# A change to a kernel

A Trainium2 kernel in raw Bass. Each change is traced through the code before it is run; then its result is given, and at the end why.

## The inputs

From the reference program:

~~~python
kernel_name = 'mk_macaron_d2_jaxref_r8_0a67de'
~~~

The reference program's inputs, by name, type and shape:

~~~text
L0_attn_hidden_states: float32 [16, 256, 256]
L0_attn_Wq: float32 [256, 1024]
L0_attn_Wk: float32 [256, 1024]
L0_attn_Wv: float32 [256, 2048]
L0_attn_Wg: float32 [256, 2048]
L0_attn_Ws: float32 [256, 1024]
L0_attn_Wo: float32 [2048, 256]
L0_attn_g_norm_weight: float32 [128]
L0_ffn_gate_w: float32 [64, 256]
L0_ffn_w_gate: float32 [64, 256, 128]
L0_ffn_w_up: float32 [64, 256, 128]
L0_ffn_w_down: float32 [64, 128, 256]
L1_attn_Wi: float32 [256, 256]
L1_attn_Wf: float32 [256, 256]
L1_attn_Wg: float32 [256, 256]
L1_attn_Wo: float32 [256, 256]
L1_attn_gnorm_w: float32 [256]
L1_ffn_lut: float32 [16]
L1_ffn_gate_idx: int32 [688, 256]
L1_ffn_up_idx: int32 [688, 256]
L1_ffn_down_idx: int32 [256, 688]
~~~

## The kernel

This version passes the check below. Parts that the changes do not touch are left out, as marked.

~~~python
import itertools
from contextlib import ExitStack
import concourse.bass as bass
from concourse import mybir
F32 = mybir.dt.float32
F32R = mybir.dt.float32r
U32 = mybir.dt.uint32
I32 = mybir.dt.int32
ALU = mybir.AluOpType
ACT = mybir.ActivationFunctionType
AX = mybir.AxisListType
P = 128
D = 256
DC = D // P
B, T = 16, 256
NTOK = B * T
NTILE = NTOK // P
E, F, CAP = 64, 128, 128
H, DK, DV, M = 16, 64, 128, 64
INTER = 688
NLUT = 16
FT = -(-INTER // P)
# ... lines 23 to 25 left out
PIECE = 2048
# ... lines 27 to 37 left out
    def sb(self, name, shape, dt=F32):
        return self.ctx.enter_context(self.nc.sbuf_tensor(self.tag + name, shape, dt))
# ... lines 40 to 62 left out
def constants(nc, mem):
    c = {
        "ident": mem.sb("ident", [P, P]),
        "causal": mem.sb("causal", [P, 3, P]),
# ... lines 67 to 76 left out
    with nc.Block(no_gpsimd_drain=True) as block:
        @block.gpsimd
        def _(pool):
# ... lines 80 to 91 left out
            for k in range(4):
                own = slice(32 * k, 32 * k + 32)
# ... lines 94 to 110 left out
def moe_router(nc, cst, tag, past, x_src, gate_w, rows, fresh, slot_tok, counts, behind=()):
# ... lines 112 to 115 left out
    S = 3
    ZFIRST = 5
    NG = E // 4
    NB = 6
    TRIPLES = (range(0, 3), range(3, 6), range(6, 8), range(8, 11), range(11, 14), range(14, 16))
    with ExitStack() as ctx:
        mem = Mem(nc, ctx, tag)
# ... lines 123 to 133 left out
        lnT = mem.sb("lnT", [P, 2, DC, 2 * P])
        lg = mem.sb("lg", [P, 2, 2, 2, E])
        mx = mem.sb("mx", [P, 2, 4, 8])
        below = mem.sb("below", [P, 2, 4, E])
# ... lines 138 to 153 left out
        bank = [mem.ps(f"bank{k}", [P, 512]) for k in range(NB)]
# ... lines 155 to 164 left out
        top, below_ok, exps, den_ok, rden_ok, weights = (
# ... lines 166 to 205 left out
        with nc.Block(no_gpsimd_drain=True) as block:
# ... lines 207 to 324 left out
            def _(dve):
# ... lines 326 to 334 left out
                def choose(j):
# ... lines 336 to 345 left out
                    nc.vector.tensor_tensor(out=below[:, j % 2, :, :], in0=lg[:, j % 2, :, :, :].rearrange("p u h e -> p (u h) e"),
                                            in1=mx[:, j % 2, :, 0].unsqueeze(2).to_broadcast([P, 4, E]), op=ALU.subtract).then_inc(below_ok, 1)
# ... lines 348 to 359 left out
                for j in range(NJ):
# ... lines 361 to 369 left out
                    for u in range(2):
                        dve.wait_ge(maskT[u], j + 1)
                        at = slice((2 * j + u) * P, (2 * j + u + 1) * P)
                        nc.vector.tensor_tensor_scan(cum[:, at], cst["causal"][:, 1, :], psM[u][:, :], 0.0,
                                                     ALU.mult, ALU.add).then_inc(keyed[u], 1)
# ... lines 375 to 380 left out
                for half in range(2):
                    own = slice(half * (NG // 2), (half + 1) * (NG // 2))
# ... lines 383 to 386 left out
                    for g in range(own.start, own.stop):
                        nc.vector.scalar_tensor_tensor(out=holds[:, g, :], in0=cst["slot_row"][:, :], scalar=passed[:, g:g + 1],
                                                       in1=reached[:, g, :], op0=ALU.is_lt, op1=ALU.mult).then_inc(holds_ok, 1)
# ... lines 390 to 405 left out
                for signed in (by_four[:, 0:split, 1], by_four[:, :, 3]):
                    nc.vector.tensor_scalar(signed, signed, 0.5, float(P // 2), ALU.mult, ALU.add).then_inc(halved, 1)
                nc.vector.tensor_scalar(fill[:, :], tbase[:, :], 0.0, cst["slot_pad"][:, 0:1], ALU.is_equal, ALU.mult).then_inc(filled, 1)
# ... lines 409 to 416 left out
            def _(pe):
                def turn(j):
                    for u in range(2):
# ... lines 420 to 422 left out
                        for h in range(2):
                            for c in range(DC):
                                nc.tensor.transpose(psT[u][:, c, h * P:(h + 1) * P], row[:, j, u, h, c * P:(c + 1) * P],
                                                    cst["ident"][:, :]).then_inc(turned[u], 1)
# ... lines 427 to 438 left out
                        nc.tensor.transpose(psF[:, :], cst["ident"][:, :], cst["ident"][:, :])
                pe.wait_ge(gw_here, 16)
                for c in range(DC):
                    nc.tensor.transpose(psG[:, c, :], gw_in[:, c * P:(c + 1) * P], cst["ident"][0:E, 0:E]).then_inc(gw_turned, 1)
# ... lines 443 to 448 left out
                for j in range(NJ):
                    for u in range(2):
# ... lines 451 to 453 left out
                        nc.tensor.transpose(psM[u][:, :], chosen[:, u, :, :].rearrange("p h e -> p (h e)"),
                                            cst["ident"][:, :]).then_inc(maskT[u], 1)
# ... lines 456 to 463 left out
                nc.tensor.matmul(psG[:, 0, 0:NG], cst["earlier"][:, :], local[:, :, P - 1], start=True, stop=True).then_inc(lo_ps, 1)
                for u in range(2):
                    pe.wait_ge(keyed[u], NJ)
                for k in range(4 * len(TRIPLES)):
# ... lines 468 to 472 left out
                    own = slice(32 * e4, 32 * e4 + 32)
# ... lines 474 to 480 left out
def moe_experts(nc, cst, tag, past, rows, w_gate, w_up, w_down, slot_tok, stream_a, stream_b, pool_dma, run, wide=None, scales_here=None, turns=None):
    U = 8
    V = 8
    W = 4
    AHEAD = 6
    with ExitStack() as ctx:
        mem = Mem(nc, ctx, tag)
# ... lines 488 to 523 left out
        def half_of(h):
            piece = pieces[h // 2]
            at = slice((h % 2) * (PIECE // 2), (h % 2 + 1) * (PIECE // 2))
# ... lines 527 to 529 left out
        with nc.Block(no_gpsimd_drain=True) as block:
# ... lines 531 to 565 left out
            def _(pe):
                def rows_turned(e):
# ... lines 568 to 571 left out
                    for c in range(DC):
                        nc.tensor.transpose(psX[u][:, c, :], xg[:, e % U, c * P:(c + 1) * P], cst["ident"][:, :]).then_inc(turned[u], 1)
# ... lines 574 to 590 left out
                def turn_group(k):
# ... lines 592 to 595 left out
                    at = 0
                    for src in srcs:
                        rows, cols = src.shape
                        mm = nc.tensor.transpose(psW[k % 2][0:cols, at:at + rows], src, cst["ident"][0:rows, 0:rows])
# ... lines 600 to 647 left out
            def _(dve):
# ... lines 649 to 657 left out
                def weighted(e):
# ... lines 659 to 662 left out
                    nc.vector.tensor_scalar(y[:, e % W, :], psY[u][:, :], xg[:, k, D + e:D + e + 1], 0.5, ALU.mult, ALU.mult).then_inc(y_ok[u], 1)
# ... lines 664 to 671 left out
                for e in range(E):
# ... lines 673 to 676 left out
                    nc.vector.tensor_tensor(out=hT[:, u, :], in0=psH[u][:, 1, :], in1=sil[:, u, :],
                                            op=ALU.mult).then_inc(gated[u], 1)
# ... lines 679 to 696 left out
def attention(nc, cst, w, tag, past, stream_a, stream_b, x_out, second, zero_row, indices, looked_up):
    HQ = 4
    QPB = H // HQ
    TT = T // P
    NH = HQ // 2
    N = QPB * B
    with ExitStack() as ctx:
        mem = Mem(nc, ctx, tag)
        xab = mem.sb("xab", [P, 2, TT, D])
        xs, ln = xab[:, 0, :, :], xab[:, 1, :, :]
# ... lines 707 to 709 left out
        ve = mem.sb("ve", [P, TT])
        rstd = mem.sb("rstd", [P, TT])
        lnT = mem.sb("lnT", [P, 2, DC, T], F32R)
        qT = mem.sb("qT", [P, NH, T])
        kT = mem.sb("kT", [P, NH, T])
        em = mem.sb("em", [P, TT, HQ * M])
        emT = mem.sb("emT", [P, NH, T])
# ... lines 717 to 726 stand in the diff
        sm = mem.sb("sm", [P, TT * HQ])
        es = mem.sb("es", [P, TT * HQ])
        pzT = mem.sb("pzT", [P, NH, T])
        ss = mem.sb("ss", [P, TT * HQ])
        ms = mem.sb("ms", [P, TT * HQ])
        orstd = mem.sb("orstd", [P, TT, HQ])
        o1 = mem.sb("o1", [P, TT, HQ * DV])
        o2 = o1
        oT = mem.sb("oT", [P, 2, HQ, T], F32R)
        index = mem.sb("index", [P, 3, LCOL], I32)
        pick = mem.sb("pick", [P, 3, LCOL])
        found = mem.sb("found", [P, 3, LCOL])
        psA = [mem.ps(f"psA{k}", [P, 512]) for k in range(2)]
# ... lines 740 to 756 stand in the diff
        bv = stream_b[0:NTOK, :].rearrange("(b t p) d -> b p t d", t=TT, p=P)
        ov = x_out[0:NTOK, :].rearrange("(b t p) d -> b p t d", t=TT, p=P)
        def over_slots(stat):
            return stat[:, :].unsqueeze(2).to_broadcast([P, TT * HQ, M])
        def flat(a):
            return a.rearrange("p a b -> p (a b)")
        def of_parity(p, heads):
            return heads.rearrange("p (s q v) -> p s q v", q=2, v=DV)[:, :, p, :]
        def read_out(p):
            return psD[:, p, :].rearrange("p (s v) -> p s v", v=DV)
        with nc.Block(no_gpsimd_drain=True) as block:
            @block.sync
            def _(sp):
# ... lines 770 to 782 left out
                def store(b):
                    sp.wait_ge(acc_ok, QPB * b + QPB)
# ... lines 785 to 787 left out
                for b in range(B):
                    if b + 1 < B:
                        load(b + 1)
                    for t in range(TT):
                        at = (TT * b + t) * P
                        sp.dma_start(second[at:at + P, :], zero_row).then_inc(zeroed, 16)
# ... lines 794 to 799 left out
                sp.wait_ge(x_out_done, 16 * B)
                sp.wait_ge(looked_out, 48 * B)
                sp.wait_ge(zeroed, 16 * (NTILE + 2))
            @block.gpsimd
            def _(pool):
# ... lines 805 to 807 left out
                def rstd_of_stream(b):
# ... lines 809 to 811 left out
                    nc.gpsimd.tensor_tensor(out=rstd[:, :], in0=ve[:, :], in1=cst["minus_half"][:, 0:TT], op=ALU.pow).then_inc(rstd_ok, 1)
# ... lines 813 to 817 left out
                def look_up(b, codes):
                    for c in codes:
                        if c == 0:
# ... lines 821 to 824 left out
                            nc.gpsimd.tensor_scalar(found[:, :, :], index[:, :, :], 0.0, w["lut"][:, 0:1],
                                                    ALU.is_equal, ALU.mult).then_inc(looked, 1)
                        else:
                            pool.wait_ge(looked, NLUT * b + c)
                            nc.gpsimd.tensor_scalar(pick[:, :, :], index[:, :, :], float(c), w["lut"][:, c:c + 1],
                                                    ALU.is_equal, ALU.mult).then_inc(picked, 1)
# ... lines 831 to 837 left out
                for n in range(N):
                    b, q = divmod(n, QPB)
                    more = b + 1 < B
# ... lines 841 to 847 left out
                    nc.gpsimd.tensor_tensor(out=flat(orstd[:, :, :]), in0=ms[:, :], in1=cst["minus_half"][:, 0:TT * HQ], op=ALU.pow).then_inc(orstd_ok, 1)
                    pool.wait_ge(orstd_ok, n + 1)
                    pool.wait_ge(o1_ok, TT * n + TT)
                    for a in range(NH):
                        part = o1[:, :, :].rearrange("p t (h v) -> p t h v", v=DV)[:, :, 2 * a:2 * a + 2, :]
                        nc.gpsimd.tensor_tensor(out=part, in0=part, in1=orstd[:, :, 2 * a:2 * a + 2].unsqueeze(3).to_broadcast([P, TT, 2, DV]),
                                                op=ALU.mult).then_inc(o2_ok, 1)
            @block.scalar
            def _(act):
                def copy(out, in_, done, scale=1.0):
                    nc.scalar.activation(out, in_, ACT.Copy, scale=scale).then_inc(done, 1)
                def high_of_stream(b):
# ... lines 860 to 866 stand in the diff
                def query(m):
                    act.wait_ge(q_ps, m + 1)
                    copy(flat(qT[:, :, :]), psA[1 - m % 2], q_ok, scale=DK ** -0.5)
                def key(m):
                    act.wait_ge(k_ps, m + 1)
                    copy(flat(kT[:, :, :]), psA[m % 2], k_ok)
                def exp_s(m):
                    act.wait_ge(sc_ok, m + 1)
                    nc.scalar.activation(em[:, :, :], em[:, :, :], ACT.Exp).then_inc(em_ok, 1)
                def turned_exps(m):
                    act.wait_ge(scan_ok, NH * m + NH)
                    if m > 0:
                        act.wait_ge(bt_ps, 2 * m)
                    copy(flat(emT[:, :, :]), psC[1], et_ok)
# ... lines 881 to 886 stand in the diff
                    act.wait_ge(g_ps, TT * m + t + 1)
                    nc.scalar.activation(tg[:, t, :], psA[(1 - m % 2) if t == 0 else m % 2], ACT.Tanh, scale=0.5).then_inc(th_ok, 1)
                def high_of_output(n):
                    for a in range(NH):
                        act.wait_ge(ot_ps, NH * n + a + 1)
                        copy(oT[:, 0, 2 * a:2 * a + 2, :].rearrange("p a t -> p (a t)"), psD[:, a, :], oth_ok)
                high_of_stream(0)
                value(0, 0)
                exp_s(0)
# ... lines 896 to 901 stand in the diff
                for n in range(N):
                    ahead = n + 1 < N
                    if ahead:
                        value(n + 1, 0)
                    state_copy(n)
                    if ahead:
                        exp_s(n + 1)
                        value(n + 1, 1)
                    act.wait_ge(sub_ok, n + 1)
                    nc.scalar.activation(ez, ez, ACT.Exp).then_inc(pe_ok, 1)
                    if ahead:
                        query(n + 1)
                    if n > 0:
# ... lines 915 to 932 stand in the diff
                def moments_of_stream(b):
                    dve.wait_ge(xs_ok, b + 1)
                    for t in range(TT):
                        nc.vector.bn_stats(bs[:, t, :], xs[:, t, :]).then_inc(stats, 1)
                    dve.wait_ge(stats, TT * b + TT)
                    for t in range(TT):
                        nc.vector.bn_aggr(mv[:, t, :], bs[:, t, :]).then_inc(moments, 1)
                def normalise_stream(b):
                    dve.wait_ge(rstd_ok, b + 1)
                    for t in range(TT):
                        nc.vector.tensor_scalar(ln[:, t, :], xs[:, t, :], mv[:, t, 0:1], rstd[:, t:t + 1],
# ... lines 944 to 950 stand in the diff
                        dve.wait_ge(oth_ok, NH * n + a + 1)
                        nc.vector.tensor_tensor(out=oT[:, 1, 2 * a:2 * a + 2, :].rearrange("p a t -> p (a t)"), in0=psD[:, a, :],
                                                in1=oT[:, 0, 2 * a:2 * a + 2, :].rearrange("p a t -> p (a t)"),
                                                op=ALU.subtract).then_inc(otl_ok, 1)
                def add_output(n):
                    dve.wait_ge(out_ps, n + 1)
                    dve.wait_ge(xacc_ok, n // QPB + 1)
                    if n > 0:
                        dve.wait_ge(acc_ok, n)
                    nc.vector.tensor_tensor(out=xacc[:, :, :].rearrange("p t d -> p (t d)"), in0=psC[0],
                                            in1=xacc[:, :, :].rearrange("p t d -> p (t d)"), op=ALU.add).then_inc(acc_ok, 1)
# ... lines 962 to 977 stand in the diff
                                                   op0=ALU.add, op1=ALU.mult).then_inc(tg_ok, 1)
                def gated_output(n, p):
                    nc.vector.tensor_tensor(out=of_parity(p, flat(o1[:, :, :])), in0=read_out(p), in1=of_parity(p, flat(tg[:, :, :])),
                                            op=ALU.mult).then_inc(o1_ok, 1)
                def running_sum(m, a):
                    dve.wait_ge(et_ps, m + 1)
                    part = psC[1][:, a * T:(a + 1) * T]
                    nc.vector.tensor_tensor_scan(rz[:, a, :], cst["causal"][:, 1, 0:1].to_broadcast([P, T]), part, 0.0, ALU.mult, ALU.add).then_inc(scan_ok, 1)
                def invert(m, a):
                    dve.wait_ge(scan_ok, NH * m + a + 1)
                    nc.vector.reciprocal(rz[:, a, :], rz[:, a, :]).then_inc(rz_ok, 1)
                def squares(n):
                    dve.wait_ge(sq_ok, TT * n + TT)
                    nc.vector.reduce_sum(ss[:, :], sq.rearrange("p (s v) -> p s v", v=DV), axis=AX.X).then_inc(ss_ok, 1)
                    dve.wait_ge(ss_ok, n + 1)
                    dve.wait_ge(es_ok, n + 1)
                    nc.vector.scalar_tensor_tensor(out=ms[:, :], in0=ss[:, :], scalar=4.0 / DV, in1=es[:, :],
                                                   op0=ALU.mult, op1=ALU.add).then_inc(ms_ok, 1)
                moments_of_stream(0)
                normalise_stream(0)
                low_of_stream(0)
                clip(0)
                for a in range(NH):
# ... lines 1001 to 1009 stand in the diff
                    dve.wait_ge(ok_ps, n + 1)
                    dve.wait_ge(rz_ok, NH * n + NH)
                    nc.vector.tensor_tensor(out=flat(okn), in0=psC[0], in1=flat(rz[:, :, :]), op=ALU.mult).then_inc(okn_ok, 1)
                    if ahead:
                        clip(n + 1)
                    dve.wait_ge(okb_ps, n + 1)
                    nc.vector.reduce_max(mxs[:, :], psC[1].rearrange("p (s m) -> p s m", m=M), axis=AX.X).then_inc(mx_ok, 1)
                    dve.wait_ge(mx_ok, n + 1)
                    nc.vector.tensor_tensor(out=ez, in0=psC[1].rearrange("p (s m) -> p s m", m=M), in1=over_slots(mxs),
                                            op=ALU.subtract).then_inc(sub_ok, 1)
                    dve.wait_ge(pe_ok, n + 1)
                    nc.vector.reduce_sum(sm[:, :], ez, axis=AX.X).then_inc(sm_ok, 1)
                    dve.wait_ge(sm_ok, n + 1)
                    nc.vector.scalar_tensor_tensor(out=es[:, :], in0=sm[:, :], scalar=4.0 * EPS, in1=sm[:, :],
                                                   op0=ALU.mult, op1=ALU.mult).then_inc(es_ok, 1)
                    if q == 2 and b + 1 < B:
                        normalise_stream(b + 1)
                    if q == 1 and b + 1 < B:
                        moments_of_stream(b + 1)
                    dve.wait_ge(ezt_ps, n + 1)
                    nc.vector.tensor_tensor(out=flat(pzT[:, :, :]), in0=psC[0], in1=flat(rz[:, :, :]), op=ALU.mult).then_inc(pzt_ok, 1)
                    if n > 0:
# ... lines 1032 to 1045 stand in the diff
                    gated_output(n, 0)
# ... lines 1047 to 1056 stand in the diff
            @block.tensor
            def _(pe):
                ident = cst["ident"][:, :]
# ... lines 1060 to 1069 stand in the diff
                    for c in range(DC):
                        mm = split_matmul(nc, dst, [lnT[:, part, c, t * P:(t + 1) * P] for part in range(2)],
                                          [w[name][part][:, c, at_col:at_col + width] for part in range(2)],
                                          c == 0, c == DC - 1)
                    if ready is not None:
                        mm.then_inc(ready, 1)
                def project_turned(name, dst, m, ready):
                    for a in range(NH):
                        col = (m % QPB * NH + a) * 2 * DK
                        for c in range(DC):
                            mm = split_matmul(nc, dst[:, a * T:(a + 1) * T], [w[name][part][:, c, col:col + 2 * DK] for part in range(2)],
                                              [lnT[:, part, c, :] for part in range(2)], c == 0, c == DC - 1)
                    mm.then_inc(ready, 1)
                def value(m, t):
                    if t == 0:
                        pe.wait_ge(lnTl_ok, m // QPB + 1)
                        if m > 0:
                            pe.wait_ge(tg_ok, TT * m - 1)
                    else:
                        pe.wait_ge(v_ok, TT * m + 1)
                    project("v", psA[m % 2], m, t, HQ * DV, v_ps)
                def slots(m):
                    if m > 0:
                        pe.wait_ge(tg_ok, TT * m)
                    bank = psA[1 - m % 2]
                    project("s", bank[:, 0:HQ * M], m, 0, HQ * M, None)
                    project("s", bank[:, HQ * M:2 * HQ * M], m, 1, HQ * M, s_ps)
                def query(m):
                    pe.wait_ge(sc_ok, m + 1)
                    project_turned("q", psA[1 - m % 2], m, q_ps)
                def key(m):
# ... lines 1101 to 1110 stand in the diff
                    for t in range(TT):
# ... lines 1112 to 1131 stand in the diff
                            h, r = 2 * a + p, p * M
                            mm = nc.tensor.matmul(psS[r:r + M, a * DV:(a + 1) * DV], em[:, 0, h * M:(h + 1) * M],
                                                  v[:, n % 2, 0, h * DV:(h + 1) * DV], start=True, stop=True)
                    mm.then_inc(st_ps, 1)
                def scores_b(n):
# ... lines 1137 to 1168 stand in the diff
                    pe.wait_ge(et_ok, n + 1)
                    for t in range(TT):
                        for a in range(NH):
                            mm = nc.tensor.transpose(psC[1][:, t * HQ * M + a * P:t * HQ * M + (a + 1) * P], okn[:, a, t * P:(t + 1) * P], ident)
                    mm.then_inc(okb_ps, 1)
                def turn_weights(n):
                    pe.wait_ge(pe_ok, n + 1)
                    for t in range(TT):
                        for a in range(NH):
                            mm = nc.tensor.transpose(psC[0][:, a * T + t * P:a * T + (t + 1) * P],
# ... lines 1179 to 1184 stand in the diff
                            for t in range(TT):
# ... lines 1186 to 1192 stand in the diff
                        for h in (2 * a, 2 * a + 1):
                            for t in range(TT):
                                mm = nc.tensor.transpose(psD[:, a, (h % 2) * T + t * P:(h % 2) * T + (t + 1) * P],
                                                         o2[:, t, h * DV:(h + 1) * DV], ident)
                        mm.then_inc(ot_ps, 1)
                def output(n):
                    pe.wait_ge(otl_ok, NH * n + NH)
                    for t in range(TT):
                        for h in range(HQ):
                            mm = split_matmul(nc, psC[0][:, t * D:(t + 1) * D], [oT[:, part, h, t * P:(t + 1) * P] for part in range(2)],
                                              [w["o"][part][:, n % QPB * HQ + h, :] for part in range(2)], h == 0, h == HQ - 1)
                    mm.then_inc(out_ps, 1)
                turn_stream(0)
                value(0, 0)
                slots(0)
                value(0, 1)
# ... lines 1209 to 1224 stand in the diff
                        value(n + 1, 1)
                        query(n + 1)
                    turn_weights(n)
                    if ahead:
                        turn_exps(n + 1)
                    if n > 0:
                        turn_output(n - 1)
# ... lines 1232 to 1249 stand in the diff
        past.held.close()
    return mem
def gate_up_groups(w_gu, wguT):
    groups = []
    for c in range(DC):
        cols = slice(c * P, (c + 1) * P)
        whole = [w_gu[k][:, f, cols] for k in range(2) for f in range(FT - 1)]
        tails = [w_gu[0][0:FLAST, FT - 1, cols], w_gu[1][0:UP_AT - FLAST, FT - 1, cols], w_gu[1][0:FLAST, FT - 1, cols]]
        for first in range(0, len(whole), 4):
            srcs = whole[first:first + 4]
            at, end = first * P, (first + len(srcs)) * P
            if end == TAIL:
                srcs, end = srcs + tails, GUW
            groups.append((wguT[:, 0, c, at:end], wguT[:, 1, c, at:end], srcs, 0))
# ... lines 1264 to 1285 left out
    nc.tensor.matmul(out, lhs[0], rhs[0], start=first, stop=False)
    nc.tensor.matmul(out, lhs[0], rhs[1], start=False, stop=False)
    return nc.tensor.matmul(out, lhs[1], rhs[0], start=False, stop=last)
def closing(nc, cst, tag, past, sources, x_out, wguT, wdT, whT, woT, norm_w):
    G = 4
    U = NTILE // G
    W = G * P
    SEQ = W // T
    with ExitStack() as ctx:
        mem = Mem(nc, ctx, tag)
# ... lines 1296 to 1304 left out
        ln = mem.sb("ln", [P, 3, G, D])
        lnT = mem.sb("lnT", [P, 3, 2, DC, W], F32R)
# ... lines 1307 to 1342 left out
        def flat(a):
            return a.rearrange("p c t -> p (c t)")
        with nc.Block() as block:
# ... lines 1346 to 1375 left out
            def _(pool):
# ... lines 1377 to 1387 left out
                def gates(m):
                    pool.wait_ge(tf_ok, DC * m + DC)
                    pool.wait_ge(o_ok, DC * SEQ * m)
                    nc.gpsimd.tensor_scalar(gate[:, :, :], tf[:, :, :], 0.5, 0.5, ALU.mult, ALU.add).then_inc(gate_ok, 1)
                    nc.gpsimd.tensor_scalar(rest[:, :, :], tf[:, :, :], -0.25, 0.25, ALU.mult, ALU.add).then_inc(rest_ok, 1)
                def values(m):
                    pool.wait_ge(rest_ok, m + 1)
                    pool.wait_ge(ai_ok, DC * m + DC)
                    nc.gpsimd.tensor_tensor(out=rest[:, :, :], in0=ai[:, :, :], in1=rest[:, :, :], op=ALU.mult).then_inc(val_ok, 1)
# ... lines 1397 to 1399 left out
                def norm_of_scan(m):
# ... lines 1401 to 1403 left out
                    nc.gpsimd.tensor_tensor(out=orstd[:, :], in0=ms[:, :], in1=cst["minus_half"][:, 0:G], op=ALU.pow).then_inc(orstd_ok, 1)
# ... lines 1405 to 1407 left out
                nc.gpsimd.tensor_scalar(nwh[:, :], nw[:, :], 0.5, None, ALU.mult).then_inc(nw_ok, 1)
# ... lines 1409 to 1423 left out
            def _(act):
                def turned(stage, m):
                    act.wait_ge(ln_ps[stage], m + 1)
                    for c in range(DC):
                        nc.scalar.activation(lnT[:, stage, 0, c, :], psT[c], ACT.Copy).then_inc(lnT_hi[stage], 1)
                def silu(stage, m, f):
                    act.wait_ge(gate_ps[stage], FT * m + f + 1)
                    bank = pair[ffn_pair(stage, f)][0]
# ... lines 1432 to 1437 left out
                def tanhs(m):
# ... lines 1439 to 1441 left out
                    for k, dst, ready, done in ((0, tf, f_ps, tf_ok), (1, ti, i_ps, ti_ok), (0, tg, g_ps, tg_ok)):
                        for c in range(DC):
                            act.wait_ge(ready, DC * m + c + 1)
                            nc.scalar.activation(dst[:, c, :], pair[k][c], ACT.Tanh, scale=0.5).then_inc(done, 1)
# ... lines 1446 to 1486 left out
            def _(dve):
# ... lines 1488 to 1505 left out
                def normalise(stage, m):
# ... lines 1507 to 1509 left out
                    for g in range(G):
                        nc.vector.tensor_scalar(ln[:, stage, g, :], x_of[stage][:, m % 2, g, :], mv[:, stage, g, 0:1],
                                                rstd[:, stage, g:g + 1], ALU.subtract, ALU.mult).then_inc(ln_ok[stage], 1)
# ... lines 1513 to 1517 left out
                def gated(stage, m, f):
# ... lines 1519 to 1524 left out
                    bank = pair[ffn_pair(stage, f)][1 if f < FT - 1 else 0]
                    nc.vector.tensor_tensor(out=hs[to, stage // 2, f % 2, :], in0=bank[n, :], in1=sil[n, stage // 2, f % 2, :],
                                            op=ALU.mult).then_inc(h_ok[stage], 1)
# ... lines 1528 to 1533 left out
                def result(stage, m, k):
# ... lines 1535 to 1544 left out
                    nc.vector.scalar_tensor_tensor(out=out.rearrange("p g d -> p (g d)"), in0=psY[k], scalar=0.5,
                                                   in1=x_of[stage][:, m % 2, 2 * k:2 * k + 2, :].rearrange("p g d -> p (g d)"),
                                                   op0=ALU.mult, op1=ALU.add).then_inc(res_ok[stage], 1)
                def gate_inputs(m):
                    for k, t, a, ready, free, done in ((1, ti, ai, ti_ok, val_ok, ai_ok), (0, tg, ag, tg_ok, pT_ok, ag_ok)):
                        if m > 0:
                            dve.wait_ge(free, m if k == 1 else DC * m)
                        for c in range(DC):
                            dve.wait_ge(ready, DC * m + c + 1)
                            nc.vector.scalar_tensor_tensor(out=a[:, c, :], in0=t[:, c, :], scalar=1.0, in1=pair[k][c],
                                                           op0=ALU.add, op1=ALU.mult).then_inc(done, 1)
                def scans(m):
# ... lines 1557 to 1561 left out
                    for c in range(DC):
                        for b in range(SEQ):
                            at = slice(b * T, (b + 1) * T)
                            nc.vector.tensor_tensor_scan(o[:, c, at], gate[:, c, at], rest[:, c, at], 0.0, ALU.mult, ALU.add).then_inc(o_ok, 1)
                def weighted(m):
# ... lines 1567 to 1570 left out
                    for c in range(DC):
                        nc.vector.scalar_tensor_tensor(out=pT[:, c, :], in0=ag[:, c, :], scalar=nwh[:, c:c + 1], in1=o[:, c, :],
                                                       op0=ALU.mult, op1=ALU.mult).then_inc(pT_ok, 1)
                def mean_square(m):
                    dve.wait_ge(ss_ps, m + 1)
                    nc.vector.tensor_scalar(ms[:, :], psT[0][:, 0:G], 1.0 / D, EPS, ALU.mult, ALU.add).then_inc(ms_ok, 1)
                def mixed(m, k):
# ... lines 1578 to 1580 left out
                    for g in (2 * k, 2 * k + 1):
                        dve.wait_ge(out_ps, 2 * m + g // 2 + 1)
                        nc.vector.scalar_tensor_tensor(out=x3[:, m % 2, g, :], in0=psY[g // 2][:, (g % 2) * D:(g % 2 + 1) * D],
                                                       scalar=orstd[:, g:g + 1], in1=x2[:, m % 2, g, :],
                                                       op0=ALU.mult, op1=ALU.add).then_inc(res_ok[MID], 1)
# ... lines 1586 to 1590 left out
                for i in range(U + 3):
                    first, mid, last, done = unit(i, 0), unit(i, 1), unit(i, 2), unit(i, 3)
# ... lines 1593 to 1640 left out
            def _(pe):
# ... lines 1642 to 1654 left out
                            mm = nc.tensor.transpose(psT[c][:, g * P:(g + 1) * P], ln[:, stage, g, c * P:(c + 1) * P], cst["ident"][:, :])
# ... lines 1656 to 1661 left out
                def gate_up(stage, m, f):
                    banks = pair[ffn_pair(stage, f)]
# ... lines 1664 to 1691 left out
                        mm = nc.tensor.matmul(psT[0][:, g:g + 1], osq[:, 0, g * P:(g + 1) * P], cst["causal"][:, 1, 0:1],
                                              start=True, stop=True)
# ... lines 1694 to 1759 left out
def macaron(nc, x, Wq, Wk, Wv, Wg, Ws, Wo, g_norm, gate_w, w_gate, w_up, w_down,
# ... lines 1761 to 1769 left out
    with ExitStack() as ctx:
        mem = Mem(nc, ctx)
        slot_tok = mem.sb("slot_tok", [P, E], U32)
        pool_dma = [mem.sem(f"got{k}") for k in range(8)], mem.sem2("added")
        cst = constants(nc, mem)
        with ExitStack() as inner:
# ... lines 1776 to 1783 left out
            for name, src in (("q", Wq), ("k", Wk), ("s", Ws), ("v", Wv), ("g", Wg), ("o", Wo)):
# ... lines 1785 to 1787 left out
                for r in range(cut):
                    at = slice(r * PIECE, (r + 1) * PIECE)
# ... lines 1790 to 1850 left out
~~~

## The check

Each version is built for the chip and then run in the instruction-level simulator with its race detector on. The run must end, and the outputs must be finite and agree with the reference within bounds. A version can fail by a data race, a semaphore race, a deadlock, NaN or inf, wrong values, a read of memory that it has not written, or a refusal by the build. The simulator fills memory that was never written with NaN and refuses most reads of bytes that still belong to an earlier tile. The race detector takes semaphore waits and drains, with what follows from them, as order. Queue order serves between TensorE's matmuls and transposes, except in the row-tile case below; on another engine it does not order a compute instruction's write after an earlier compute instruction's read, whatever the distance. It also counts as data races, when nothing orders them, two engines on one PSUM bank and 32-partition quadrant, reads included; two matmuls from different row tiles of one tiling mode into one bank and quadrant; and two Pool instructions in which different Q7 cores both read or both write the same 16 partitions, the cores being counted from each operand's start partition. A wait on an engine's compute instruction covers its earlier compute instructions. Most reads of SBUF or PSUM bytes last written under another tensor's name are refused, padding included.

## Change 1, to the kernel above

~~~diff
--- before.py
+++ after.py
@@ -717,10 +717,11 @@
         v = mem.sb("v", [P, 2, TT, HQ * DV])
         tg = mem.sb("tg", [P, TT, HQ * DV])
         rz = mem.sb("rz", [P, NH, T])
-        at = mem.sb("at", [P, HQ, 3 * P])
-        bt = at.rearrange("p h i -> p (h i)")[:, 0:HQ * T].rearrange("p (q s i) -> p q s i", q=2, i=P)
-        state = at.rearrange("p h i -> p (h i)")[:, HQ * T:HQ * T + NH * DV].rearrange("p (a v) -> p a v", a=NH)
+        at = mem.sb("at", [P, 2, HQ, P])
+        below = mem.sb("below", [P, 2, NH, P])
+        state = below[:, 0, :, :]
         sq = mem.sb("sq", [P, TT * HQ * DV])
+        bt = sq.rearrange("p (q s i) -> p q s i", q=2, i=P)
         okn = sq[:, 0:NH * T].rearrange("p (a t) -> p a t", a=NH)
         ez = sq[:, NH * T:2 * NH * T].rearrange("p (s m) -> p s m", m=M)
         mxs = mem.sb("mxs", [P, TT * HQ])
@@ -740,17 +741,15 @@
         psB = [mem.ps(f"psB{k}", [P, 512]) for k in range(2)]
         psC = [mem.ps(f"psC{k}", [P, 512]) for k in range(2)]
         psD = mem.ps("psD", [P, 2, 512])
-        psO = [psD[:, k, :] for k in range(2)]
-        first_banks = psB + [psC[1], psO[0]]
         psS = psB[0][:, 0:NH * DV]
         names = ("x_here x_out_done xs_ok xacc_ok stats moments shifted rstd_ok ln_ok ln_ps lnTh_ok lnTl_ok "
                  "v_ps v_ok q_ps q_ok k_ps k_ok g_ps th_ok tg_ok s_ps sc_ok em_ok scan_ok rz_ok et_ps et_ok "
-                 "at_ps at_ok ok_ps st_ps st_ok okn_ok okb_ps mx_ok sub_ok pe_ok sm_ok es_ok ezt_ps pzt_ok bt_ps bt_ok "
+                 "at_ps at_ok below_ps below_ok ok_ps st_ps st_ok okn_ok okb_ps mx_ok sub_ok pe_ok sm_ok es_ok ezt_ps pzt_ok bt_ps bt_ok "
                  "ov_ps sq_ok ss_ok ms_ok orstd_ok o1_ok o2_ok ot_ps oth_ok otl_ok out_ps acc_ok "
                  "index_here picked looked looked_out zeroed")
         (x_here, x_out_done, xs_ok, xacc_ok, stats, moments, shifted, rstd_ok, ln_ok, ln_ps, lnTh_ok, lnTl_ok,
          v_ps, v_ok, q_ps, q_ok, k_ps, k_ok, g_ps, th_ok, tg_ok, s_ps, sc_ok, em_ok, scan_ok, rz_ok, et_ps, et_ok,
-         at_ps, at_ok, ok_ps, st_ps, st_ok, okn_ok, okb_ps, mx_ok, sub_ok, pe_ok, sm_ok, es_ok, ezt_ps, pzt_ok, bt_ps, bt_ok,
+         at_ps, at_ok, below_ps, below_ok, ok_ps, st_ps, st_ok, okn_ok, okb_ps, mx_ok, sub_ok, pe_ok, sm_ok, es_ok, ezt_ps, pzt_ok, bt_ps, bt_ok,
          ov_ps, sq_ok, ss_ok, ms_ok, orstd_ok, o1_ok, o2_ok, ot_ps, oth_ok, otl_ok, out_ps, acc_ok,
          index_here, picked, looked, looked_out, zeroed) = (mem.sem(n) for n in names.split())
         av = stream_a[0:NTOK, :].rearrange("(b t p) d -> b p t d", t=TT, p=P)
@@ -860,7 +859,7 @@
                     act.wait_ge(ln_ps, b + 1)
                     if b > 0:
                         act.wait_ge(g_ps, TT * QPB * b)
-                    copy(lnT[:, 0, :, :].rearrange("p c t -> p (c t)"), psC[0], lnTh_ok)
+                    copy(lnT[:, 0, :, :].rearrange("p c t -> p (c t)"), psB[1], lnTh_ok)
                 def value(m, t):
                     act.wait_ge(v_ps, TT * m + t + 1)
                     copy(v[:, m % 2, t, :], psA[m % 2], v_ok)
@@ -881,6 +880,10 @@
                 def state_copy(n):
                     act.wait_ge(st_ps, n + 1)
                     copy(flat(state), psS, st_ok)
+                def below_copy(m):
+                    for p in range(2):
+                        act.wait_ge(below_ps, 2 * m + p + 1)
+                        copy(flat(below[:, p, :, :]), psD[:, p, 0:NH * P], below_ok)
                 def gate_tanh(m, t):
                     if m > 0:
                         act.wait_ge(o1_ok, TT * m)
@@ -896,6 +899,7 @@
                 value(0, 1)
                 query(0)
                 key(0)
+                below_copy(0)
                 turned_exps(0)
                 gate_tanh(0, 0)
                 gate_tanh(0, 1)
@@ -915,18 +919,19 @@
                         high_of_output(n - 1)
                     if ahead:
                         key(n + 1)
+                        below_copy(n + 1)
                         turned_exps(n + 1)
-                        if (n + 1) % QPB == QPB - 1 and n + 2 < N:
-                            high_of_stream((n + 1) // QPB + 1)
                     for p in range(2):
                         if p == 0:
-                            act.wait_ge(ov_ps, 2 * n + 1)
+                            act.wait_ge(ov_ps, n + 1)
                         else:
                             act.wait_ge(o1_ok, 2 * n + 1)
                         nc.scalar.activation(of_parity(p, sq), read_out(p), ACT.Square).then_inc(sq_ok, 1)
                     if ahead:
                         gate_tanh(n + 1, 0)
                         gate_tanh(n + 1, 1)
+                        if (n + 1) % QPB == QPB - 1 and n + 2 < N:
+                            high_of_stream((n + 1) // QPB + 1)
                 high_of_output(N - 1)
             @block.vector
             def _(dve):
@@ -944,7 +949,7 @@
                                                 ALU.subtract, ALU.mult).then_inc(ln_ok, 1)
                 def low_of_stream(b):
                     dve.wait_ge(lnTh_ok, b + 1)
-                    nc.vector.tensor_tensor(out=lnT[:, 1, :, :].rearrange("p c t -> p (c t)"), in0=psC[0],
+                    nc.vector.tensor_tensor(out=lnT[:, 1, :, :].rearrange("p c t -> p (c t)"), in0=psB[1],
                                             in1=lnT[:, 0, :, :].rearrange("p c t -> p (c t)"), op=ALU.subtract).then_inc(lnTl_ok, 1)
                 def low_of_output(n):
                     for a in range(NH):
@@ -962,16 +967,15 @@
                 def clip(m):
                     dve.wait_ge(s_ps, m + 1)
                     nc.vector.tensor_scalar(flat(em[:, :, :]), psA[1 - m % 2], -32.0, 32.0, ALU.max, ALU.min).then_inc(sc_ok, 1)
+                def masked(out, banks, at, ready, done):
+                    for p in range(2):
+                        dve.wait_ge(ready, 2 * at + p + 1)
+                        nc.vector.tensor_tensor(out=out[:, p, :, :], in0=banks[p].rearrange("p (s i) -> p s i", i=P),
+                                                in1=cst["causal"][:, 0, :].unsqueeze(1).to_broadcast([P, HQ, P]), op=ALU.mult).then_inc(done, 1)
                 def masked_first(m):
-                    for h in range(HQ):
-                        dve.wait_ge(at_ps, HQ * m + h + 1)
-                        nc.vector.tensor_tensor(out=at[:, h, :], in0=first_banks[h][:, 0:3 * P],
-                                                in1=cst["causal"][:, :, :].rearrange("p a i -> p (a i)"), op=ALU.mult).then_inc(at_ok, 1)
+                    masked(at, [psA[1 - m % 2], psA[m % 2]], m, at_ps, at_ok)
                 def masked_second(n):
-                    for p in range(2):
-                        dve.wait_ge(bt_ps, 2 * n + p + 1)
-                        nc.vector.tensor_tensor(out=bt[:, p, :, :], in0=psB[p].rearrange("p (s i) -> p s i", i=P),
-                                                in1=cst["causal"][:, 0, :].unsqueeze(1).to_broadcast([P, HQ, P]), op=ALU.mult).then_inc(bt_ok, 1)
+                    masked(bt, psB, n, bt_ps, bt_ok)
                 def gate(m, t):
                     dve.wait_ge(th_ok, TT * m + t + 1)
                     nc.vector.scalar_tensor_tensor(out=tg[:, t, :], in0=tg[:, t, :], scalar=1.0, in1=psA[(1 - m % 2) if t == 0 else m % 2],
@@ -1001,9 +1005,9 @@
                     running_sum(0, a)
                 for a in range(NH):
                     invert(0, a)
+                masked_first(0)
                 gate(0, 0)
                 gate(0, 1)
-                masked_first(0)
                 for n in range(N):
                     b, q = divmod(n, QPB)
                     ahead = n + 1 < N
@@ -1032,14 +1036,13 @@
                         low_of_output(n - 1)
                     masked_second(n)
                     if ahead:
+                        masked_first(n + 1)
                         dve.wait_ge(pzt_ok, n + 1)
                         running_sum(n + 1, 0)
                         running_sum(n + 1, 1)
-                        invert(n + 1, 0)
-                        if (n + 1) % QPB == QPB - 1 and n + 2 < N:
-                            low_of_stream((n + 1) // QPB + 1)
-                        invert(n + 1, 1)
-                    dve.wait_ge(ov_ps, 2 * n + 2)
+                    if n > 0:
+                        add_output(n - 1)
+                    dve.wait_ge(ov_ps, n + 1)
                     dve.wait_ge(tg_ok, TT * n + TT)
                     gated_output(n, 1)
                     dve.wait_ge(sq_ok, 2 * n + 1)
@@ -1047,10 +1050,10 @@
                     if ahead:
                         gate(n + 1, 0)
                         gate(n + 1, 1)
-                    if n > 0:
-                        add_output(n - 1)
-                    if ahead:
-                        masked_first(n + 1)
+                        if (n + 1) % QPB == QPB - 1 and n + 2 < N:
+                            low_of_stream((n + 1) // QPB + 1)
+                        invert(n + 1, 0)
+                        invert(n + 1, 1)
                     squares(n)
                 low_of_output(N - 1)
                 add_output(N - 1)
@@ -1060,10 +1063,10 @@
                 def turn_stream(b):
                     pe.wait_ge(ln_ok, TT * b + TT)
                     if b > 0:
-                        pe.wait_ge(pzt_ok, QPB * b - 1)
+                        pe.wait_ge(bt_ok, 2 * (QPB * b - 1))
                     for t in range(TT):
                         for c in range(DC):
-                            mm = nc.tensor.transpose(psC[0][:, c * T + t * P:c * T + (t + 1) * P], ln[:, t, c * P:(c + 1) * P], ident)
+                            mm = nc.tensor.transpose(psB[1][:, c * T + t * P:c * T + (t + 1) * P], ln[:, t, c * P:(c + 1) * P], ident)
                     mm.then_inc(ln_ps, 1)
                 def project(name, dst, m, t, width, ready):
                     at_col = m % QPB * width
@@ -1101,10 +1104,7 @@
                     pe.wait_ge(v_ok, TT * m + 2)
                     project_turned("k", psA[m % 2], m, k_ps)
                 def gate(m, t):
-                    if t == 0:
-                        pe.wait_ge(q_ok, m + 1)
-                    else:
-                        pe.wait_ge(k_ok, m + 1)
+                    pe.wait_ge(at_ok, 2 * m + t + 1)
                     project("g", psA[(1 - m % 2) if t == 0 else m % 2], m, t, HQ * DV, g_ps)
                 def turn_exps(m):
                     pe.wait_ge(em_ok, m + 1)
@@ -1112,20 +1112,28 @@
                         for a in range(NH):
                             mm = nc.tensor.transpose(psC[1][:, a * T + t * P:a * T + (t + 1) * P], em[:, t, a * P:(a + 1) * P], ident)
                     mm.then_inc(et_ps, 1)
+                def own_scores(lhs, rhs, banks, ready):
+                    for a in range(NH):
+                        for t in range(TT):
+                            for p in range(2):
+                                r, own = p * DK, slice(t * P, (t + 1) * P)
+                                mm = nc.tensor.matmul(banks[p][:, (a * TT + t) * P:(a * TT + t + 1) * P], lhs[r:r + DK, a, own], rhs[r:r + DK, a, own],
+                                                      start=True, stop=True)
+                                if a == NH - 1 and t == TT - 1:
+                                    mm.then_inc(ready, 1)
                 def scores_a(m):
                     pe.wait_ge(k_ok, m + 1)
                     pe.wait_ge(q_ok, m + 1)
-                    pe.wait_ge(et_ok, m + 1)
-                    if m > 0:
-                        pe.wait_ge(bt_ok, 2 * m)
-                    for h in range(HQ):
-                        if h == 3 and m > 0:
-                            pe.wait_ge(o1_ok, TT * m)
-                            pe.wait_ge(sq_ok, TT * m)
-                        bank, a, r = first_banks[h], h // 2, (h % 2) * DK
-                        nc.tensor.matmul(bank[:, 0:2 * P], kT[r:r + DK, a, 0:P], qT[r:r + DK, a, 0:T], start=True, stop=True)
-                        nc.tensor.matmul(bank[:, 2 * P:3 * P], kT[r:r + DK, a, P:T], qT[r:r + DK, a, P:T],
-                                         start=True, stop=True).then_inc(at_ps, 1)
+                    own_scores(kT, qT, [psA[1 - m % 2], psA[m % 2]], at_ps)
+                def scores_below(m):
+                    if m > 1:
+                        pe.wait_ge(otl_ok, NH * (m - 1))
+                    for a in range(NH):
+                        for p in range(2):
+                            r = p * DK
+                            mm = nc.tensor.matmul(psD[:, p, a * P:(a + 1) * P], kT[r:r + DK, a, 0:P], qT[r:r + DK, a, P:T], start=True, stop=True)
+                            if m == 0 and a == NH - 1:
+                                mm.then_inc(below_ps, 1)
                 def state_of_slots(n):
                     for a in range(NH):
                         for p in range(2):
@@ -1137,32 +1145,28 @@
                     pe.wait_ge(pzt_ok, n + 1)
                     pe.wait_ge(et_ok, n + 1)
                     pe.wait_ge(st_ok, n + 1)
-                    for a in range(NH):
-                        for t in range(TT):
-                            for p in range(2):
-                                r, own = p * M, slice(t * P, (t + 1) * P)
-                                mm = nc.tensor.matmul(psB[p][:, (a * TT + t) * P:(a * TT + t + 1) * P], emT[r:r + M, a, own], pzT[r:r + M, a, own],
-                                                      start=True, stop=True)
-                                if a == NH - 1 and t == TT - 1:
-                                    mm.then_inc(bt_ps, 1)
-                def state_read(n):
-                    if n > 0:
-                        pe.wait_ge(otl_ok, NH * n)
+                    pe.wait_ge(lnTl_ok, n // QPB + 1)
+                    own_scores(emT, pzT, psB, bt_ps)
+                def state_read(n, more):
                     for a in range(NH):
                         for p in range(2):
                             r = p * M
-                            nc.tensor.matmul(psD[:, p, (NH + a) * DV:(NH + a + 1) * DV], pzT[r:r + M, a, P:T], state[r:r + M, a, :],
-                                             start=(a == 0), stop=False, skip_group_check=True)
+                            mm = nc.tensor.matmul(psD[:, p, (NH + a) * DV:(NH + a + 1) * DV], pzT[r:r + M, a, P:T], state[r:r + M, a, :],
+                                                  start=(a == 0), stop=False, skip_group_check=True)
+                            if more and a == NH - 1:
+                                mm.then_inc(below_ps, 1)
                 def slots_read(n):
                     if n > 1:
                         pe.wait_ge(acc_ok, n - 1)
+                    pe.wait_ge(at_ok, 2 * n + 2)
+                    pe.wait_ge(below_ok, 2 * n + 2)
                     for a in range(NH):
-                        pe.wait_ge(at_ok, HQ * n + 2 * a + 2)
-                        for i, (t, j) in enumerate(((0, 0), (1, 0), (1, 1))):
-                            for h in (2 * a, 2 * a + 1):
-                                r = (h % 2) * M
+                        for t, j in ((0, 0), (1, 0), (1, 1)):
+                            for p in range(2):
+                                h, r = 2 * a + p, p * M
+                                scores = at[:, p, a * TT + t, :] if t == j else below[:, p, a, :]
                                 mm = nc.tensor.matmul(psC[0][r:r + M, a * T + t * P:a * T + (t + 1) * P], em[:, j, h * M:(h + 1) * M],
-                                                      at[:, h, i * P:(i + 1) * P], start=(j == 0), stop=(j == t))
+                                                      scores, start=(j == 0), stop=(j == t))
                     mm.then_inc(ok_ps, 1)
                 def turn_back(n):
                     pe.wait_ge(okn_ok, n + 1)
@@ -1179,6 +1183,8 @@
                                                      ez[:, t * HQ + 2 * a:t * HQ + 2 * a + 2, :].rearrange("p h m -> p (h m)"), ident)
                     mm.then_inc(ezt_ps, 1)
                 def over_j(n):
+                    if n + 1 < N:
+                        pe.wait_ge(below_ok, 2 * n + 4)
                     for p in range(2):
                         pe.wait_ge(bt_ok, 2 * n + p + 1)
                         for a in range(NH):
@@ -1186,7 +1192,7 @@
                                 h = 2 * a + p
                                 mm = nc.tensor.matmul(psD[:, p, (t * NH + a) * DV:(t * NH + a + 1) * DV], bt[:, p, a * TT + t, :],
                                                       v[:, n % 2, t, h * DV:(h + 1) * DV], start=False, stop=True, skip_group_check=True)
-                        mm.then_inc(ov_ps, 1)
+                    mm.then_inc(ov_ps, 1)
                 def turn_output(n):
                     for a in range(NH):
                         pe.wait_ge(o2_ok, NH * n + a + 1)
@@ -1209,16 +1215,16 @@
                 query(0)
                 key(0)
                 turn_exps(0)
+                scores_a(0)
+                scores_below(0)
                 gate(0, 0)
                 gate(0, 1)
-                scores_a(0)
                 for n in range(N):
                     ahead = n + 1 < N
-                    if ahead:
-                        value(n + 1, 0)
                     slots_read(n)
                     state_of_slots(n)
                     if ahead:
+                        value(n + 1, 0)
                         slots(n + 1)
                     turn_back(n)
                     if ahead:
@@ -1232,18 +1238,18 @@
                     if ahead:
                         key(n + 1)
                     scores_b(n)
-                    state_read(n)
+                    if ahead:
+                        scores_a(n + 1)
+                        scores_below(n + 1)
+                    state_read(n, ahead)
+                    if n > 0:
+                        output(n - 1)
+                    over_j(n)
                     if ahead:
                         gate(n + 1, 0)
                         if (n + 1) % QPB == QPB - 1 and n + 2 < N:
                             turn_stream((n + 1) // QPB + 1)
                         gate(n + 1, 1)
-                    over_j(n)
-                    if n > 0:
-                        pe.wait_ge(lnTl_ok, min((n + 1) // QPB + (2 if (n + 1) % QPB == QPB - 1 else 1), B))
-                        output(n - 1)
-                    if ahead:
-                        scores_a(n + 1)
                 turn_output(N - 1)
                 pe.wait_ge(acc_ok, N - 1)
                 output(N - 1)
~~~

### Trace

1. The hunks in order.
- Buffers: `at` becomes [P,2,HQ,P]. New `below` is [P,2,NH,P], `state` is `below[:, 0, :, :]`, and `bt` now lies over all of `sq`.
- Names: `psO` and `first_banks` go; `below_ps` and `below_ok` are added.
- ACT: `high_of_stream` reads psB[1] and moves after the tanhs. `below_copy` is new, called before `turned_exps`. The square waits `ov_ps` n+1.
- DVE: `low_of_stream` reads psB[1]. `masked` serves both masks; `masked_first` reads the two psA banks. `add_output`, `invert` and `low_of_stream` move.
- PE: `turn_stream` writes psB[1]; `gate` waits `at_ok`. `own_scores` is shared, `scores_a` uses psA, and `scores_below` uses psD columns 0..255. `state_read` raises `below_ps`, `slots_read` waits `at_ok` and `below_ok`, and `over_j` raises `ov_ps` once. The loop is reordered.

2. Space. Old `at` was 4·384·4 = 6144 B. New `at` is 2·4·128·4 = 4096 B and `below` 2·2·128·4 = 2048 B, again 6144 B. `bt` needs 2·4·128 = 1024 columns; `sq` has TT·HQ·DV = 1024. No growth.

3. psA rotation. Does `scores_a(m)` overwrite q or k before the copies? It waits `k_ok` m+1 and `q_ok` m+1. At m = 1 it writes psA[0] with p=0 and psA[1] with p=1, so the two row tiles (0..63 and 64..127) have different banks. `gate(1,0)` waits `at_ok` 3, the read of psA[0]; `gate(1,1)` waits `at_ok` 4, the read of psA[1]. `value(n+1, 0)` waits `tg_ok` 2n+1, which covers `gate(n,0)` in the same bank.

4. `at` reuse. `masked_first(n+1)` waits `at_ps`, raised by `scores_a(n+1)`, which stands after `slots_read(n)` on PE. The wait covers the earlier PE reads.

5. `bt` over `okn` and `ez`. `masked_second(n)` writes after DVE has waited `okb_ps` and `ezt_ps`, so PE has read both. `sm_ok` closes the vector read of `ez`. ACT squares into `sq` only after `ov_ps` n+1, raised after the last `over_j` matmul, when `bt` has been read. The next `okn` write follows `squares`, whose own `ss_ok` wait closes its read of `sq`. This alias holds.

6. psB. `state_of_slots(n)` writes psB[0] without a wait of its own; `over_j(n-1)` has already waited `bt_ok` 2n, so the old reads are over. With QPB = 4, `turn_stream(1)` runs at n=2 after `over_j(2)`, and its wait `bt_ok` 2·3 = 6 is met. `scores_b(3)` waits only `lnTl_ok` 1, but `value(4, 0)` earlier in iteration 3 waits `lnTl_ok` 2, so psB[1] has been read by both engines. `high_of_stream(1)` waits `g_ps` 8, that is all gate projections of m = 0..3, before it overwrites `lnT`.

7. psD flags. `scores_below(n+1)` fills columns 0..255 of bank p; `state_read(n, more)` then writes 256..511 with `start=(a == 0)`. Per the Trainium skill's PSUM page, the start clears the bits of the whole bank on the written quadrants but leaves data, so the below scores survive. `over_j` with `start=False` overwrites columns 0..255 and adds in 256..511 as intended. It waits `below_ok` 2n+4, so the copies have finished.

8. psD bank conflict with the copy. Could ACT read bank p while PE writes it? At n=0, `below_ps` is 2 from `scores_below(0)`. `state_read(0, True)` raises it to 3 at (a=1,p=0) and 4 at (a=1,p=1). `below_copy(1)` waits 2·1+0+1 = 3, then 4. When it reads bank 0, the last bank-0 matmul has finished and (a=1,p=1) writes bank 1. The PSUM side is in order.

9. SBUF destination of that copy. `copy(flat(below[:, p, :, :]), psD[:, p, 0:NH * P], below_ok)` with p=0 writes all 128 partitions of `below[:, 0, :, :]`, and `state = below[:, 0, :, :]` is the same memory. Has every reader of `state` finished at `below_ps` 3? The order in `state_read` is (0,0), (0,1), (1,0), (1,1). The increment to 3 sits on (1,0). The matmul (1,1) still reads `state[r:r + M, a, :]` = `state[64:128, 1, :]`, and its own increment takes the count to 4.

10. A search for another order. Before `below_copy(1)` ACT waits on `k_ps`, `q_ps`, `sub_ok` and `st_ps`, all raised before the (1,1) read or by other engines not after it. `scores_b` waits `st_ok`, which orders `state_copy` before the read but not the read before the later write. A wait on (1,0) covers only earlier PE instructions; (1,1) is later. The write of `below[64:128, 0, 1, :]` by ACT and the read by PE are therefore unordered. This repeats for n = 0..62; at n=63 `more` is False and there is no copy.

11. The other uses of the alias. `state_copy(n)` waits `st_ps`, raised after `slots_read(n)` on PE, so the read of `below[:, 0]` there is covered. `below_copy` with p=1 writes `below[:, 1]`, whose reader is `slots_read(n)`, earlier still. Only the p=0 copy is exposed.

12. Deadlock. In iteration n PE runs `scores_b`, `scores_a(n+1)`, `scores_below(n+1)`, `state_read`, `output(n-1)`, `over_j`. `scores_below(m)` waits `otl_ok` NH·(m-1), given by `low_of_output(n-1)` before `masked_second(n)` on DVE. `over_j` waits `below_ok` from ACT, whose copy needs only `state_read`. ACT's `turned_exps(n+1)` needs `running_sum`, which DVE reaches after `masked_first(n+1)`, whose `at_ps` needs the copies of q and k. `add_output(n-1)` needs `output(n-1)`, before `over_j`. No cycle is visible on the printed lines.

13. Weighing. Buffers, banks, accumulation flags and waits otherwise close. The one fault is the `below`/`state` alias: the first increment of `state_read` releases the ACT write while the (a=1,p=1) matmul still has to read that memory. No schedule supplies the missing order, and it appears already at n=0, so the race detector should report a data race between ACT's write and TensorE's read of `below`.

Verdict before the run: it fails with a data race (chance of passing: 6 in 100).

### Result

The version failed with a data race.

~~~text
RaceCondition: Single-core race (core 0)
WRITE(a_below) without proper synchronization with prior op READ(a_below) which is PE instruction #1011, but this WRITE is only synchronized with PE instructions through #1010.
Prior Instruction I-12038 :  PE Matmult out=[dt.float32@a_psD_set+896:[[1024, 128], [1, 128]]] in=[dt.float32@a_below_set+32896:[[512, 64], [1, 128]], dt.float32@a_pzT_set+33152:[[512, 64], [1, 128]]] start_tensor_calc=False stop_tensor_calc=False tile_size=(64, 128) tile_position=(64, 0)  update:S[a_below_ps]++1
Current Instruction I-5950 : ACT Activation wait:S[a_below_ps]>=3 out=[dt.float32@a_below_set:[[512, 128], [1, 256]]] in=[dt.float32@a_psD_set:[[1024, 128], [1, 256]], 0, 1, 0] func=ActivationFunctionType.Copy  update:S[a_below_ok]++1
~~~

## Trying a fix

Steps 9 and 10 found this fault. PE #1010 is the (a=1, p=0) matmul that brings `a_below_ps` to 3; #1011, I-12038 at tile_position (64, 0), reads `a_below`, which ACT's I-5950 overwrites. The repair needs count 4 before the first copy; the increment order makes the wait the place.

~~~diff
--- before.py
+++ after.py
@@ -882,6 +882,6 @@
                     copy(flat(state), psS, st_ok)
                 def below_copy(m):
+                    act.wait_ge(below_ps, 2 * m + 2)
                     for p in range(2):
-                        act.wait_ge(below_ps, 2 * m + p + 1)
                         copy(flat(below[:, p, :, :]), psD[:, p, 0:NH * P], below_ok)
                 def gate_tanh(m, t):
~~~

Count 2m+2 is raised by the last matmul of `state_read`, so both copies follow every read of `state`. At m = 0 `scores_below(0)` already supplies 2. The later wait closes no cycle: PE reaches that matmul without `below_ok` of this round, and only `over_j` waits for the copies. The remaining risk is a second fault behind the first, since the run stopped at n = 0; the `sq` alias and the moved psB[1] stream look closed. Chance of passing: 86 in 100.

The patched version failed with a data race.

~~~text
PsumBankConflict: PSUM bank conflict (core 0): PE WRITE(a_psD) and the earlier Activation READ(a_psD) both use PSUM bank 6, partitions 0-31, and nothing orders them: the earlier instruction is Activation instruction #1295 and engine PE is only synchronized with Activation instructions through #1294. Two engines may not access one 2048-byte PSUM bank within the same 32-partition quadrant at the same time, reads included and whether or not their bytes overlap (here partitions 0-127 on Activation and 0-127 on PE): the bank is one single-ported RAM per partition and the hardware does not arbitrate. On trn2 the NEFF runs to completion and NRT reports TRAINIUM_NC_ERROR_TYPE_PSUM_COLLISION (NRT_EXEC_COMPLETED_WITH_ERR, code 1004), a colliding read can return corrupted data and a colliding Activation or DVE write is mostly dropped; measured for every pairing of a PE write, an Activation read or write and a DVE read or write in one block, clean across quadrants and across banks. Order the two with a semaphore wait, or put them on different banks. (neuron-cc's scheduler fences such pairs, in a
~~~

### A second try, on top of the first

The first fault is gone; the run now shows one it hid. PE writes psD bank 6, partitions 0-127, with Activation #1295 reading it; PE is ordered only through #1294. The message's end is cut. Eight one-bank tensors' worth in order, psA, psB, psC, psD, make bank 6 `psD[:, 0, :]`, likely counted from 0. Change 1 removed `pe.wait_ge(otl_ok, NH * n)` from `state_read`; `scores_below(n + 1)` carries that wait, but only under `if ahead`. At n = 63 it is not called, so `state_read(63)` starts bank 0 while `high_of_output(62)` may still copy it. `output(62)` waits `otl_ok` only afterwards. The removed wait has to stand before that write on every round, so `state_read` is its place. It also covers the DVE reads in `low_of_output(62)`.

~~~diff
--- before.py
+++ after.py
@@ -1149,4 +1149,6 @@
                     own_scores(emT, pzT, psB, bt_ps)
                 def state_read(n, more):
+                    if n > 0:
+                        pe.wait_ge(otl_ok, NH * n)
                     for a in range(NH):
                         for p in range(2):
~~~

With `otl_ok` at 126 before `state_read(63)`, both engines have read the transposed output of n = 62. In earlier rounds `scores_below(n + 1)` already waits for the same count, so nothing changes there. No cycle arises: `low_of_output(62)` needs `turn_output(62)`, earlier on PE, and stands before `masked_second(63)` on DVE. The fault lies in the last round, so little is left to hide another; the drain after the loop waits `o2_ok` and `acc_ok`. Chance of passing: 90 in 100.

The patched version passed the check.

The run bears out both causes, and the patch cures both faults in the simulator; it was not run on a chip. The copy's overlap with the last matmul is given up. "only `over_j` waits for the copies" is false: `slots_read` has `pe.wait_ge(below_ok, 2 * n + 2)`.

## Why change 1 failed

The rule that decides the first fault is that a wait on an engine's compute instruction covers that instruction and its earlier compute instructions, never a later one; it is in the check, and the alias is in the code. Before the change `state` lay in columns 1024..1279 of `at`, which `masked_first(n + 1)` also wrote for h = 2 and 3, but its `at_ps` waits were met only in `scores_a(n + 1)`, after `state_read(n)` on PE.

The second rule is also in the check: two engines on one PSUM bank and quadrant need an order, reads included. The wait that gave it stood inside `state_read` and so held on the last trip too.

On a chip the Trainium skill calls unsynchronised access to one memory a real hazard. Whether ACT's start-up would let the read finish first is not settled (not run).

The trace in hindsight. The trace's verdict was right. Steps 9 and 10 decided it, naming the exact pair.

Step 13 is false in "The one fault" and "waits otherwise close". No step weighed the wait that the change took out of `state_read`, and step 12 names the one in `scores_below` without asking about the round in which that function is not called. The first try's run showed the bank conflict that follows, and the patched version, with the wait restored, passed. The DVE read in `low_of_output(62)` was exposed as well, since `pzt_ok` 64 precedes it; the message names the Activation read. The patched version ran to its end, which agrees with the no-cycle finding of step 12.

To carry over. When a change lays a copy's destination over a matmul operand, check that some wait ahead of the copy is met only at the last matmul that reads it, or later. When a wait moves into a function called under `if ahead`, check the last trip as well.
